# A change to a kernel

A Trainium2 kernel in raw Bass. Each change is traced through the code before it is run; then its result is given, and at the end why.

## The inputs

From the reference program:

~~~python
kernel_name = 'mk_flamingo_gated_d4_seqx_r8_ba4da6'
~~~

The reference program's inputs, by name, type and shape:

~~~text
x: float32 [32, 64, 512]
ctx_4096: float32 [32, 64, 512]
pos_BxS2: int32 [32, 64]
mask_BxSxS2_ik0: int32 [32, 64, 64]
g_xattn: float32 [4]
g_ffn: float32 [4]
L0_xattn_Wq: float32 [512, 512]
L0_xattn_bq: float32 [512]
L0_xattn_Wk: float32 [512, 512]
L0_xattn_bk: float32 [512]
L0_ffn_W_base: float32 [512, 512]
L0_ffn_b_base: float32 [512]
L0_ffn_W_router: float32 [8, 512]
L0_ffn_A_stack: float32 [8, 16, 512]
L0_ffn_B_stack: float32 [8, 512, 16]
L1_xattn_Wq: float32 [64, 64]
L1_xattn_bq: float32 [64]
L1_xattn_Wk: float32 [64, 64]
L1_xattn_bk: float32 [64]
L1_xattn_Wv: float32 [64, 64]
L1_xattn_bv: float32 [64]
L1_xattn_Wo: float32 [64, 64]
L1_xattn_bo: float32 [64]
L1_ffn_base_W: float32 [512, 512]
L1_ffn_base_b: float32 [512]
L1_ffn_router_W: float32 [15, 512]
L1_ffn_router_b: float32 [15]
L1_ffn_A: float32 [8, 16, 512]
L1_ffn_B: float32 [8, 512, 16]
L1_ffn_expert_map: int32 [15]
L2_xattn_Wq_d: float32 [512, 64]
L2_xattn_W_qk: float32 [64, 512]
L2_xattn_Wkv_d: float32 [512, 32]
L2_xattn_Wv_u: float32 [32, 512]
L2_ffn_weight: float32 [512, 512]
L2_ffn_bias: float32 [512]
L2_ffn_gate_w: float32 [8, 512]
L2_ffn_in_channel_scale: float32 [8, 512]
L2_ffn_out_channel_scale: float32 [8, 512]
L3_xattn_Wq: float32 [512, 4096]
L3_xattn_Wk: float32 [512, 1024]
L3_xattn_Wv: float32 [512, 1024]
L3_xattn_Wo: float32 [4096, 512]
L3_ffn_A: float32 [4, 16, 512]
L3_ffn_B: float32 [4, 512, 16]
L3_ffn_Wr: float32 [4, 512]
~~~

## The kernel

This version passes the check below. Parts that the changes do not touch are left out, as marked.

~~~python
from contextlib import ExitStack, contextmanager
import numpy as np
import concourse.bass as bass
from concourse import mybir
F32 = mybir.dt.float32
I32 = mybir.dt.int32
HALF = mybir.dt.bfloat16
BF16 = mybir.dt.bfloat16
ALU = mybir.AluOpType
ACT = mybir.ActivationFunctionType
AX = mybir.AxisListType
P = 128
D = 512
C = D // P
SEQ = 64
# ... lines 16 to 18 left out
QUAD = 4
# ... lines 20 to 29 left out
KV, GROUP, HD = 8, 4, 128
# ... lines 31 to 33 left out
def new_semaphore(nc, w, name):
    handle = w["stack"].enter_context(nc.semaphore(name))
    w["semaphores"].append(handle)
    return handle
# ... lines 38 to 45 left out
def prepare_weights(nc, io, w):
    with ExitStack() as ctx:
        def sb(name, shape, dt=F32):
            return ctx.enter_context(nc.sbuf_tensor("prep_" + name, shape, dt))
        def sem(name):
            return new_semaphore(nc, w, "prep_" + name)
# ... lines 52 to 68 left out
        FIRST = 5 * 16
        block = ctx.enter_context(nc.Block())
        @block.sync
        def _(sp):
# ... lines 73 to 77 left out
            sp.wait_ge(loaded, FIRST)
# ... lines 79 to 91 left out
            for k in range(4):
                for b in range(2):
                    sp.dma_start(w["L1W"][SEQ * b:SEQ * b + SEQ, k, SEQ * b:SEQ * b + SEQ],
                                 io["L1W"][k]).then_inc(direct, 16)
                    sp.dma_start(w["L1b"][SEQ * b:SEQ * b + SEQ, k:k + 1], io["L1b"][k]).then_inc(direct, 16)
            sp.wait_ge(direct, 16 * (9 + 16))
        @block.gpsimd
        def _(pool):
# ... lines 100 to 107 left out
            st.link(pool.affine_select(out=w["ident"][:, :], in_=w["ident"][:, :], compare_op=ALU.not_equal,
                                       fill=1.0, base=0, pattern=[[-1, P]], channel_multiplier=1))
# ... lines 110 to 112 left out
            st.link(pool.affine_select(out=w["quarter"][:, :], in_=w["quarter"][:, :], compare_op=ALU.is_ge,
                                       fill=0.0, base=0, pattern=[[-L2K, 4]], channel_multiplier=1))
            st.link(pool.affine_select(out=w["quarter"][:, :], in_=w["quarter"][:, :], compare_op=ALU.is_ge,
                                       fill=0.0, base=L2K - 1, pattern=[[L2K, 4]], channel_multiplier=-1))
# ... lines 117 to 119 left out
        def _(pe):
            pe.wait_ge(loaded, FIRST)
# ... lines 122 to 139 left out
        def _(act):
            act.wait_ge(loaded, FIRST)
# ... lines 142 to 147 left out
            for k, (name, _) in enumerate(RAW):
                act.wait_ge(loaded, FIRST + 16 * (k + 1))
                act.activation(w[name + "h"][:, :, :], raw[name][:, :, :], ACT.Copy).then_inc(split_high, 1)
        @block.vector
        def _(dve):
# ... lines 153 to 163 left out
            dve.wait_ge(loaded, FIRST + 16 * (len(RAW) + 1))
# ... lines 165 to 169 left out
            dve.wait_ge(loaded, FIRST + 16 * (len(RAW) + 5))
# ... lines 171 to 178 left out
class Banks:
    def __init__(self, nc, ctx, w, prefix, plan, before=()):
        used = sorted({bank for _, bank in plan})
        self.filled = {b: new_semaphore(nc, w, f"{prefix}_filled{b}") for b in used}
        self.drained = {b: new_semaphore(nc, w, f"{prefix}_drained{b}") for b in used}
        self.ps = ctx.enter_context(nc.psum_tensor(f"{prefix}_ps", [P, 8, D], F32))
        self.at, self.uses = {}, [0] * 8
        self.before = [0] * 8
        for step, bank in before:
            self.at[step] = (bank, self.before[bank])
            self.before[bank] += 1
        for step, bank in plan:
            self.at[step] = (bank, self.before[bank] + self.uses[bank])
            self.uses[bank] += 1
    def bank(self, *step):
        return self.ps[:, self.at[step][0], :]
    def wait_free(self, eng, turn, *step):
        b, k = self.at[step]
        eng.wait_ge(self.drained[b], turn * self.uses[b] + k)
    def wait_filled(self, eng, turn, *step):
        b, k = self.at[step]
        eng.wait_ge(self.filled[b], turn * self.uses[b] + (k + 1))
    def wait_drained(self, eng, turn, *step):
        b, k = self.at[step]
        eng.wait_ge(self.drained[b], turn * self.uses[b] + (k + 1))
# ... lines 204 to 207 left out
    def fill(self, ins, *step):
        ins.then_inc(self.filled[self.at[step][0]], 1)
    def drain(self, ins, *step):
        ins.then_inc(self.drained[self.at[step][0]], 1)
class Signal:
    def __init__(self, nc, w, name, per_turn, by=1):
        self.sem, self.per_turn, self.by = new_semaphore(nc, w, name), per_turn, by
    def send(self, ins):
        ins.then_inc(self.sem, self.by)
    def wait(self, eng, turn, k):
        eng.wait_ge(self.sem, turn * (self.per_turn * self.by) + (k + 1) * self.by)
class Steps:
    def __init__(self, eng, sem, per_turn, turn):
        self.eng, self.sem, self.per_turn, self.turn, self.n = eng, sem, per_turn, turn, 0
    def step(self, ins):
        self.n += 1
        ins.then_inc(self.sem, 1)
        return self.n
    def after(self, n, eng=None):
        (eng or self.eng).wait_ge(self.sem, self.turn * self.per_turn + n)
    def link(self, ins):
        self.after(self.step(ins))
    def close(self):
        assert self.n == self.per_turn, ("steps of a turn", self.n)
def three(pe, out, lh, ll, rh, rl, first=True, last=True):
# ... lines 233 to 247 left out
def early_layers(nc, io, w):
    plan = []
# ... lines 250 to 287 left out
    with ExitStack() as ctx:
# ... lines 289 to 298 left out
        nmax, tot, rec = sb("nmax", [P, QUAD]), sb("tot", [P, QUAD]), sb("rec", [P, QUAD])
# ... lines 300 to 334 left out
        banks = Banks(nc, ctx, w, "early", plan)
# ... lines 336 to 359 left out
        dve_step, pads = new_semaphore(nc, w, "early_dve_step"), new_semaphore(nc, w, "early_pads")
        pool_step = new_semaphore(nc, w, "early_pool_step")
# ... lines 362 to 372 left out
        def _(sp):
# ... lines 374 to 437 left out
        def _(pe):
# ... lines 439 to 642 left out
        def _(act):
# ... lines 644 to 648 left out
            def route_exp(turn, f, e, nr):
                step, n = (("route", 0), nr + LORA) if f == 0 else (("route", 1), nr + LORA) if f == 1 else (("gate2",), nr)
                for j in range(QUAD):
                    banks.wait_filled(act, turn, *step, j)
                    banks.drain(act.activation(rh[:, j, 0:n], banks.bank(*step, j)[:, 0:n], ACT.Copy), *step, j)
# ... lines 654 to 657 left out
            def hsT_copy(turn, f):
                for j in range(QUAD):
                    banks.wait_filled(act, turn, "hturn", f, j)
                    banks.drain(act.activation(hsT[:, j, :], banks.bank("hturn", f, j)[:, 0:P], ACT.Copy),
                                "hturn", f, j)
            def y1_copy(turn, j):
                banks.wait_filled(act, turn, "out1", j)
                banks.drain(act.activation(y1[:, j, :], banks.bank("out1", j), ACT.Identity,
                                           bias=w["L1b"][:, 3:4]), "out1", j)
            def attention2_before(turn, j):
# ... lines 668 to 671 left out
                banks.drain(act.activation(qT2[:, s, :, :].rearrange("p m n -> p (m n)"), banks.bank("qup2", j),
                                           ACT.Copy), "qup2", j)
                banks.wait_filled(act, turn, "vup2", j)
                banks.drain(act.activation(v2[:, s, :, :].rearrange("p b n -> p (b n)"), banks.bank("vup2", j),
# ... lines 676 to 678 left out
                flat = s2[:, s, :, :].rearrange("p h k -> p (h k)")
                exp2_ready.send(act.activation(flat, flat, ACT.Exp, scale=float(L2K) ** -0.5))
            def attention2_after(turn, j):
                for half in range(2):
                    banks.wait_filled(act, turn, "prob2", j, half)
                    banks.drain(act.activation(p2T[:, j % 2, 4 * half:4 * half + 4, :].rearrange("p h n -> p (h n)"),
                                               banks.bank("prob2", j, half), ACT.Copy), "prob2", j, half)
            act.wait_ge(pads, 4)
            with act.Fori(0, TURNS) as turn:
# ... lines 688 to 694 left out
                for j in range(QUAD):
                    sm0_ready.wait(act, turn, j)
                    pr0_ready.send(act.activation(pr[:, j, :], sm[:, j, :], ACT.Exp, bias=nmax[:, j:j + 1],
                                                  scale=float(D) ** -0.5, accum_out=tot[:, j:j + 1]))
                for j in range(QUAD):
                    banks.wait_filled(act, turn, "prob0", j)
                    banks.drain(act.activation(prT[:, j, :], banks.bank("prob0", j)[:, 0:P], ACT.Copy), "prob0", j)
# ... lines 702 to 704 left out
                for j in range(QUAD):
                    if j >= 2:
                        qkv_written.wait(act, turn, j - 2)
                    for k, (step, dst, lo) in enumerate((("q1", qs, 0), ("k1", kp, 8), ("v1", vp, 8))):
                        banks.wait_filled(act, turn, step, j)
                        banks.drain(act.activation(dst[:, j % 2, lo:lo + D], banks.bank(step, j), ACT.Identity,
# ... lines 711 to 727 left out
                for j in range(QUAD):
                    banks.wait_filled(act, turn, "turn", 5, j)
                    banks.drain(act.activation(xTf[:, j, :, :].rearrange("p c n -> p (c n)"),
                                               banks.bank("turn", 5, j), ACT.Copy), "turn", 5, j)
                route_exp(turn, 2, e2, E01)
                for j in range(QUAD):
                    banks.wait_filled(act, turn, "gturn", j)
                    banks.drain(act.activation(rT2[:, j, :], banks.bank("gturn", j)[0:E01, 0:P], ACT.Copy),
                                "gturn", j)
                for j in range(QUAD):
                    banks.wait_filled(act, turn, "scale_out", j)
                    banks.drain(act.activation(osb[:, j, :], banks.bank("scale_out", j), ACT.Copy,
                                               scale=w["gates"][:, 6:7]), "scale_out", j)
# ... lines 741 to 743 left out
        def _(pool):
# ... lines 745 to 794 left out
        def _(dve):
            apart = Apart(dve, pads, 4)
            dve.wait_ge(pads, 4)
            with dve.Fori(0, TURNS) as turn:
# ... lines 799 to 819 left out
                def low(layer, n):
                    for j in range(QUAD):
                        xT_high.wait(dve, turn, 4 * n + j)
                        banks.drain(dve.tensor_tensor(xTl[:, j, :, :].rearrange("p c n -> p (c n)"),
# ... lines 824 to 841 left out
                def add_ffn(f, j):
                    banks.wait_filled(dve, turn, "base", f, j)
                    xbias_ready.wait(dve, turn, 4 * f + j)
                    banks.drain(dve.scalar_tensor_tensor(
# ... lines 846 to 849 left out
                for j in range(QUAD):
# ... lines 851 to 853 left out
                    banks.drain(dve.tensor_tensor(aT[:, j % 2, :, :],
# ... lines 855 to 860 left out
                for j in range(QUAD):
                    st.link(row_term(j))
                    banks.drain(dve.scalar_tensor_tensor(
# ... lines 864 to 879 left out
                def add0(j):
# ... lines 881 to 883 left out
                    banks.drain(dve.scalar_tensor_tensor(
# ... lines 885 to 912 left out
                for j in range(QUAD):
                    for h in range(2):
# ... lines 915 to 918 left out
                        ins = dve.tensor_tensor(ee[:, at, :], dots,
                                                mx1[:, at].unsqueeze(2).to_broadcast([P, TP // 2, WIN]), ALU.subtract)
                        banks.drain(ins, "dot1", j, h)
# ... lines 922 to 956 left out
                def attention2_before(j):
# ... lines 958 to 960 left out
                    banks.drain(dve.tensor_tensor(
                        ckv[:, s, :, :, :], low_keys.unsqueeze(2).to_broadcast([P, 2, 4, SEQ]),
                        w["quarter"][:, :].unsqueeze(1).unsqueeze(3).to_broadcast([P, 2, 4, SEQ]), ALU.mult), "low2", j)
                    for half in range(2):
                        heads = slice(8 * half, 8 * half + 8)
                        banks.wait_filled(dve, turn, "score2", j, half)
                        scores = banks.bank("score2", j, half).rearrange("p (h k) -> p h k", k=SEQ)
                        st.link(dve.tensor_reduce(mx2[:, s, heads], scores, AX.X, ALU.max))
                        banks.drain(dve.tensor_tensor(s2[:, s, heads, :], scores,
                                                      mx2[:, s, heads].unsqueeze(2).to_broadcast([P, 8, SEQ]),
                                                      ALU.subtract), "score2", j, half)
                def attention2_after(j):
# ... lines 973 to 976 left out
                    for half in range(2):
# ... lines 978 to 980 left out
                        banks.drain(dve.tensor_tensor(
# ... lines 982 to 1000 left out
                for j in range(QUAD):
                    st.after(got[j])
                    route2_ready.send(dve.tensor_scalar(comb[:, j, :], e2[:, j, :], rec[:, j:j + 1], None, ALU.mult))
                for j in range(QUAD):
                    banks.wait_filled(dve, turn, "scale_in", j)
                    flat = xTf[:, j, :, :].rearrange("p c n -> p (c n)")
                    banks.drain(dve.tensor_tensor(flat, banks.bank("scale_in", j), flat, ALU.mult), "scale_in", j)
                for j in range(QUAD):
                    banks.wait_filled(dve, turn, "sign2", j)
                    banks.drain(dve.tensor_tensor(osb[:, j, :], banks.bank("sign2", j), osb[:, j, :], ALU.mult),
                                "sign2", j)
                for j in range(QUAD):
                    banks.wait_drained(dve, turn, "sign2", j)
                    xbias_ready.wait(dve, turn, 8 + j)
                    x_done.send(dve.tensor_tensor(xq[:, j, :], xq[:, j, :], osb[:, j, :], ALU.add))
                st.close()
def prepare_last(nc, io, w):
    plan = []
    for j in range(QUAD):
        plan.append((("turn", j), j))
    plan += [(("cos",), 4), (("sin",), 5)]
    with ExitStack() as ctx:
# ... lines 1023 to 1029 left out
        mask_raw = sb("mask", [P, TILES, SEQ], I32)
# ... lines 1031 to 1035 left out
        banks = Banks(nc, ctx, w, "pl", plan)
        x_loaded = new_semaphore(nc, w, "pl_x_loaded")
        tables_loaded = new_semaphore(nc, w, "pl_tables_loaded")
        row_ready = new_semaphore(nc, w, "pl_row_ready")
        once = new_semaphore(nc, w, "pl_once")
# ... lines 1041 to 1043 left out
        dve_step = new_semaphore(nc, w, "pl_dve_step")
        pool_step = new_semaphore(nc, w, "pl_pool_step")
# ... lines 1046 to 1048 left out
        def _(sp):
            sp.dma_start(w["X"][:, :, :], io["x_mid"].rearrange("(t p) n -> p t n", p=P)).then_inc(x_loaded, 16)
# ... lines 1051 to 1060 left out
        def _(pool):
            pool.iota(row[:, :], pattern=[[P, C]], base=0, channel_multiplier=1,
                      allow_small_or_imprecise_dtypes=True).then_inc(row_ready, 1)
            with pool.Fori(0, TURNS) as turn:
                for j in range(QUAD):
                    stats_ready.wait(pool, turn, j)
                    pool.tensor_tensor(vare[:, j:j + 1], mv[:, j, 1:2], w["eps"][:, :], ALU.add)\
# ... lines 1068 to 1072 left out
                cT_low.send(pool.tensor_tensor(w["cTl"][:, :, bass.ts(turn, PER)], cT[:, :, :],
                                               w["cTh"][:, :, bass.ts(turn, PER)], ALU.subtract))
        @block.tensor
        def _(pe):
            with pe.Fori(0, TURNS) as turn:
                for j in range(QUAD):
# ... lines 1079 to 1083 left out
                    banks.fill(last, "turn", j)
                for k, step in enumerate(("cos", "sin")):
# ... lines 1086 to 1090 left out
                    banks.fill(last, step)
        @block.scalar
        def _(act):
            with act.Fori(0, TURNS) as turn:
# ... lines 1095 to 1100 left out
                for k, step in enumerate(("cos", "sin")):
                    banks.wait_filled(act, turn, step)
                    banks.drain(act.activation(w[step][:, bass.ts(turn, PER)], banks.bank(step), ACT.Copy), step)
        @block.vector
        def _(dve):
# ... lines 1106 to 1109 left out
            dve.tensor_scalar(wrap[:, :], pos[:, :], 0.0, float(POSITIONS), ALU.is_lt, ALU.mult).then_inc(once, 1)
            dve.wait_ge(once, 2)
            dve.tensor_tensor(pos[:, :], pos[:, :], wrap[:, :], ALU.add).then_inc(once, 1)
            dve.wait_ge(once, 3)
            dve.tensor_scalar(pos[:, :], pos[:, :], 0.0, float(POSITIONS - 1), ALU.max, ALU.min).then_inc(once, 1)
            dve.tensor_scalar(w["mask"][:, :, :], mask_raw[:, :, :], 0.0, MASKED, ALU.is_equal, ALU.mult)
# ... lines 1116 to 1118 left out
            with dve.Fori(0, TURNS) as turn:
                for j in range(QUAD):
                    dve.bn_stats(stats[:, j, :], w["X"][:, bass.ds(turn * QUAD + j, 1), :]).then_inc(dve_step, 1)
# ... lines 1122 to 1129 left out
                for j in range(QUAD):
                    rstd_ready.wait(dve, turn, j)
                    xn_ready.send(dve.tensor_scalar(xn[:, j, :], w["X"][:, bass.ds(turn * QUAD + j, 1), :],
                                                    mv[:, j, 0:1], rstd[:, j:j + 1], ALU.subtract, ALU.mult))
                for j in range(QUAD):
                    xT_high.wait(dve, turn, j)
                    banks.drain(dve.tensor_tensor(w["xTl"][:, :, bass.ts(turn * QUAD + j, P)],
                                                  banks.bank("turn", j).rearrange("p (c n) -> p c n", c=C),
                                                  w["xTh"][:, :, bass.ts(turn * QUAD + j, P)], ALU.subtract),
                                "turn", j)
# ... lines 1140 to 1150 stand in the diff
                plan.append((("v", n), 1))
            plan += [(("even", n, u), 5), (("odd", n, u), 6), (("out", n, u), 7)]
    with ExitStack() as ctx:
        def sb(name, shape, dt=F32):
            return ctx.enter_context(nc.sbuf_tensor("la_" + name, shape, dt))
        def signal(name, per_turn, by=1):
            return Signal(nc, w, "la_" + name, per_turn, by)
        raw_q, raw_kv, raw_o = sb("raw_q", [P, C, GROUP * HD]), sb("raw_kv", [P, 2, C, HD]), sb("raw_o", [P, GROUP, D])
        wqh, wql = sb("wqh", [P, C, GROUP * HD], HALF), sb("wql", [P, C, GROUP * HD], HALF)
        woh, wol = sb("woh", [P, GROUP, D], HALF), sb("wol", [P, GROUP, D], HALF)
        wkvh, wkvl = sb("wkvh", [P, 2, C, HD], HALF), sb("wkvl", [P, 2, C, HD], HALF)
        q, k = sb("q", [P, 2, GROUP, PER]), sb("k", [P, 2, PER])
        straight = sb("straight", [P, 2, PER])
        rot = sb("rot", [P, 2, PER])
        v2 = sb("v2", [P, 2, QUAD, 2, HD])
        s, p, pT = sb("s", [P, 2, GROUP, SEQ]), sb("p", [P, 2, GROUP, SEQ]), sb("pT", [P, 2, 2, P])
        mx, tot, rec = sb("mx", [P, 2, GROUP]), sb("tot", [P, 2, GROUP]), sb("rec", [P, 2, GROUP])
        oTh, oTl = sb("oTh", [P, 2, GROUP, P], HALF), sb("oTl", [P, 2, GROUP, P], HALF)
        banks = Banks(nc, ctx, w, "la", plan, before)
# ... lines 1170 to 1175 stand in the diff
        block = ctx.enter_context(nc.Block())
        def tokens(n):
            return slice(n * PER, (n + 1) * PER)
        PIECES = ["q0", "k", "q1", "q2", "q3", "v"]
        SPLIT_IN = [("q0", "k"), ("q1",), ("q2",), ("q3", "v")]
        def raw_high_low(piece):
            if piece in ("k", "v"):
                i = ("k", "v").index(piece)
# ... lines 1184 to 1194 stand in the diff
                sp.dma_start(raw_q[:, :, :], io["Wq3"].rearrange("(c p) n -> p c n", p=P)[:, :, bass.ts(head, GROUP * HD)])\
                  .then_inc(q_loaded.sem, 16)
                for i, name in enumerate(("Wk3", "Wv3")):
                    sp.dma_start(raw_kv[:, i, :, :],
                                 io[name].rearrange("(c p) n -> p c n", p=P)[:, :, bass.ts(head, HD)])\
                      .then_inc(q_loaded.sem, 16)
            def load_o(head):
                rows = io["Wo3"][bass.ts(head, GROUP * HD), :]
# ... lines 1203 to 1205 left out
            with sp.Fori(0, KV - 1) as turn:
                q_low.wait(sp, turn, len(PIECES) - 1)
                load_qkv(turn + 1)
                o_low.wait(sp, turn, GROUP - 1)
                load_o(turn + 1)
        @block.tensor
        def _(pe):
            def xs(t, n):
                return [t[:, c, tokens(n)] for c in range(C)]
            def next_piece(turn, piece):
                q_low.wait(pe, turn, len(PIECES) + PIECES.index(piece))
            def project_q(turn, step, n, u):
                banks.wait_free(pe, turn, *step)
                cols = slice(u * HD, (u + 1) * HD)
                banks.fill(three(pe, banks.bank(*step), [wqh[:, c, cols] for c in range(C)],
                                 [wql[:, c, cols] for c in range(C)], xs(w["xTh"], n), xs(w["xTl"], n)), *step)
            def project_k(turn, step, n):
                banks.wait_free(pe, turn, *step)
                banks.fill(three(pe, banks.bank(*step), [wkvh[:, 0, c, :] for c in range(C)],
                                 [wkvl[:, 0, c, :] for c in range(C)], xs(w["cTh"], n), xs(w["cTl"], n)), *step)
            def project_v(turn, step, n):
                banks.wait_free(pe, turn, *step)
                for t in range(QUAD):
                    cols = slice(n * PER + t * P, n * PER + (t + 1) * P)
                    last = three(pe, banks.bank(*step)[:, t * HD:(t + 1) * HD],
                                 [w["cTh"][:, c, cols] for c in range(C)], [w["cTl"][:, c, cols] for c in range(C)],
                                 [wkvh[:, 1, c, :] for c in range(C)], [wkvl[:, 1, c, :] for c in range(C)])
                banks.fill(last, *step)
            def out_projection(turn, n, u):
                for half in range(2):
                    banks.wait_drained(pe, turn, ("even", "odd")[half], n, u)
                if (n, u) == (0, 0):
                    o_low.wait(pe, turn, GROUP - 1)
                banks.wait_free(pe, turn, "out", n, u)
# ... lines 1240 to 1251 stand in the diff
                for b in range(2):
                    cols = slice(u * P + b * SEQ, u * P + (b + 1) * SEQ)
# ... lines 1254 to 1264 stand in the diff
                    last = pe.transpose(banks.bank("turn", n, u)[:, hp * P:(hp + 1) * P],
                                        p[:, u % 2, 2 * hp:2 * hp + 2, :].rearrange("p h k -> p (h k)"),
                                        w["ident"][:, :])
# ... lines 1268 to 1277 stand in the diff
                if (n, u) == (0, 0):
                    banks.wait_all_drained(pe, turn, 1)
                elif u == 0:
                    banks.wait_drained(pe, turn, "v", n - 1)
                for half, name in enumerate(("even", "odd")):
                    banks.wait_free(pe, turn, name, n, u)
                    rows = slice(SEQ * half, SEQ * half + SEQ)
                    out = banks.bank(name, n, u)[:, 0:2 * P].rearrange("p (h t) -> p h t", h=2)
                    for b in range(2):
                        cols = slice(SEQ * b, SEQ * b + SEQ)
                        last = pe.matmul(out[:, :, cols], v2[rows, m, u, b, :], pT[rows, u % 2, :, cols],
                                         start=True, stop=True)
                    banks.fill(last, name, n, u)
            def body(turn, more):
                for n in range(QUAD):
                    for u in range(QUAD):
                        unit(turn, n, u, more or n < QUAD - 1)
                if more:
                    next_piece(turn, "v")
# ... lines 1297 to 1307 stand in the diff
        @block.scalar
        def _(act):
# ... lines 1310 to 1315 stand in the diff
                    for b in range(2):
                        src = banks.bank(*step)[SEQ * b:SEQ * b + SEQ, :].rearrange("p (t n) -> p t n", t=QUAD)
                        last = act.activation(v2[SEQ * half:SEQ * half + SEQ, m, :, b, :], src, ACT.Copy)
                banks.drain(last, *step)
# ... lines 1320 to 1328 stand in the diff
                            for h in range(GROUP):
                                o_high.send(act.activation(woh[:, h, :], raw_o[:, h, :], ACT.Copy))
                        banks.wait_filled(act, turn, "turn", n, u)
                        banks.drain(act.activation(pT[:, u % 2, :, :].rearrange("p h k -> p (h k)"),
                                                   banks.bank("turn", n, u)[:, 0:2 * P], ACT.Copy), "turn", n, u)
                        if n < QUAD - 1 and u == QUAD - 1:
                            copy_v(turn, ("v", n), (n + 1) % 2)
                        for half, name in enumerate(("even", "odd")):
# ... lines 1337 to 1339 left out
                                banks.bank(name, n, u)[:, 0:2 * P].rearrange("p (h t) -> p h t", h=2), ACT.Copy))
                        if more and n == QUAD - 2:
                            if u == 0:
                                q_loaded.wait(act, turn, 1)
# ... lines 1344 to 1351 stand in the diff
            q_loaded.wait(act, 0, 0)
# ... lines 1353 to 1358 stand in the diff
        @block.gpsimd
        def _(pool):
            def add_rotation(turn, step, slot, dst):
                banks.wait_drained(pool, turn, *step)
                rope_sum.send(pool.tensor_tensor(dst, straight[:, slot, :], rot[:, slot, :], ALU.add))
            def low_of(turn, first, piece):
# ... lines 1365 to 1395 stand in the diff
        @block.vector
        def _(dve):
            def rotate(turn, k_at, slot, step, n):
                if k_at >= 2:
                    rope_sum.wait(dve, turn, k_at - 2)
                banks.wait_filled(dve, turn, *step)
                src = banks.bank(*step)
                dve.tensor_tensor(straight[:, slot, :], src, w["cos"][:, tokens(n)], ALU.mult)
# ... lines 1404 to 1409 stand in the diff
                    mine = [t[:, u % 2, :, :].rearrange("p (a b) t -> p a b t", b=2)[:, :, half, :] for t in (oTl, oTh)]
                    banks.drain(dve.tensor_tensor(
                        mine[0], banks.bank(name, n, u)[:, 0:2 * P].rearrange("p (h t) -> p h t", h=2), mine[1],
                        ALU.subtract), name, n, u)
            def add_out(turn, n, u):
                banks.wait_filled(dve, turn, "out", n, u)
                tile = w["X"][:, n * QUAD + u, :]
                banks.drain(dve.scalar_tensor_tensor(out=tile, in0=banks.bank("out", n, u),
                                                     scalar=w["gates"][:, 3:4], in1=tile, op0=ALU.mult, op1=ALU.add),
                            "out", n, u)
            def body(turn, more):
                st = Steps(dve, dve_step, LAST_STEPS, turn)
                banks.wait_all_drained(dve, turn, 7)
                for n in range(QUAD):
                    for u in range(QUAD):
# ... lines 1425 to 1453 stand in the diff
def last_ffn(nc, io, w):
    plan = [(("turn", j), j % 2) for j in range(QUAD)]
    plan += [(("route", j), 2 + j % 2) for j in range(QUAD)]
    for j in range(QUAD):
        plan += [(("hturn", j), j % 2), (("out", j), 4 + j)]
    with ExitStack() as ctx:
# ... lines 1460 to 1472 left out
        nmax, tot, rec = sb("nmax", [P, QUAD]), sb("tot", [P, QUAD]), sb("rec", [P, QUAD])
        hs, hsT = sb("hs", [P, QUAD, LORA3]), sb("hsT", [LORA3, QUAD, P])
        banks = Banks(nc, ctx, w, "lf", plan)
# ... lines 1476 to 1478 left out
        dve_step = new_semaphore(nc, w, "lf_dve_step")
        pool_step = new_semaphore(nc, w, "lf_pool_step")
        pads = new_semaphore(nc, w, "lf_pads")
        block = ctx.enter_context(nc.Block())
        @block.sync
        def _(sp):
# ... lines 1485 to 1490 left out
        def _(pool):
# ... lines 1492 to 1494 left out
            with pool.Fori(0, TURNS) as turn:
                for j in range(QUAD):
                    stats_ready.wait(pool, turn, j)
                    pool.tensor_tensor(vare[:, j:j + 1], mv[:, j, 1:2], w["eps"][:, :], ALU.add)\
# ... lines 1499 to 1503 left out
        def _(pe):
            apart = Apart(pe, pads, 3)
            with pe.Fori(0, TURNS) as turn:
                for j in range(QUAD):
# ... lines 1508 to 1512 left out
                    banks.fill(last, "turn", j)
                for j in range(QUAD):
                    banks.wait_drained(pe, turn, "turn", j)
                    banks.wait_free(pe, turn, "route", j)
                    banks.fill(three(pe, banks.bank("route", j)[:, 0:R3 + LORA3],
# ... lines 1518 to 1520 left out
                for j in range(QUAD):
                    hs_ready.wait(pe, turn, j)
                    banks.wait_free(apart, turn, "hturn", j)
                    banks.fill(pe.transpose(banks.bank("hturn", j)[0:LORA3, 0:P], hs[:, j, :], w["ident"][:, :]),
# ... lines 1525 to 1527 left out
                    banks.fill(pe.matmul(banks.bank("out", j), hsT[:, j, :], w["B3"][:, :], start=True, stop=True),
                               "out", j)
        @block.scalar
        def _(act):
            act.wait_ge(pads, 3)
            with act.Fori(0, TURNS) as turn:
# ... lines 1534 to 1537 left out
                for j in range(QUAD):
                    banks.wait_filled(act, turn, "route", j)
                    banks.drain(act.activation(rh[:, j, :], banks.bank("route", j)[:, 0:R3 + LORA3], ACT.Copy),
                                "route", j)
                for j in range(QUAD):
                    logit_ready.wait(act, turn, j)
                    expo_ready.send(act.activation(e[:, j, 0:R3], rh[:, j, 0:R3], ACT.Exp, bias=nmax[:, j:j + 1]))
                for j in range(QUAD):
                    banks.wait_filled(act, turn, "hturn", j)
                    banks.drain(act.activation(hsT[:, j, :], banks.bank("hturn", j)[0:LORA3, 0:P], ACT.Copy),
                                "hturn", j)
        @block.vector
        def _(dve):
            apart = Apart(dve, pads, 3)
            dve.wait_ge(pads, 3)
            with dve.Fori(0, TURNS) as turn:
                st = Steps(dve, dve_step, FFN_STEPS, turn)
# ... lines 1555 to 1561 left out
                def x_of(j):
                    return w["X"][:, bass.ds(turn * QUAD + j, 1), :]
# ... lines 1564 to 1567 left out
                for j in range(QUAD):
                    rstd_ready.wait(dve, turn, j)
                    xn_ready.send(dve.tensor_scalar(xn[:, j, :], x_of(j), mv[:, j, 0:1], rstd[:, j:j + 1],
                                                    ALU.subtract, ALU.mult))
                for j in range(QUAD):
                    xT_high.wait(dve, turn, j)
                    banks.drain(dve.tensor_tensor(xTl[:, j, :, :].rearrange("p c n -> p (c n)"),
                                                  banks.bank("turn", j),
                                                  xTh[:, j, :, :].rearrange("p c n -> p (c n)"), ALU.subtract),
                                "turn", j)
                for j in range(QUAD):
                    banks.wait_drained(dve, turn, "route", j)
                    logit_ready.send(dve.tensor_reduce(nmax[:, j:j + 1], rh[:, j, 0:R3], AX.X, ALU.max, negate=True))
# ... lines 1581 to 1585 left out
                each(lambda j: dve.tensor_tensor(tot[:, j:j + 1], top8[:, j, 0:1], top8[:, j, 1:2], ALU.add), got)
                got = each(lambda j: dve.tensor_copy(pick[:, j, 0:2], top8[:, j, 0:2]), got)
                got = each(lambda j: dve.reciprocal(rec[:, j:j + 1], tot[:, j:j + 1]), got)
# ... lines 1589 to 1599 left out
                for j in range(QUAD):
                    banks.wait_filled(dve, turn, "out", j)
                    dve.wait_ge(stored.sem, turn * (QUAD * 16))
                    banks.drain(dve.scalar_tensor_tensor(
# ... lines 1604 to 1692 left out
~~~

## The check

Each version is built for the chip and then run in the instruction-level simulator with its race detector on. The run must end, and the outputs must be finite and agree with the reference within bounds. A version can fail by a data race, a semaphore race, a deadlock, NaN or inf, wrong values, a read of memory that it has not written, or a refusal by the build. The simulator fills memory that was never written with NaN and refuses most reads of bytes that still belong to an earlier tile. The race detector takes semaphore waits and drains, with what follows from them, as order. Queue order serves between TensorE's matmuls and transposes, except in the row-tile case below; on another engine it does not order a compute instruction's write after an earlier compute instruction's read, whatever the distance. It also counts as data races, when nothing orders them, two engines on one PSUM bank and 32-partition quadrant, reads included; two matmuls from different row tiles of one tiling mode into one bank and quadrant; and two Pool instructions in which different Q7 cores both read or both write the same 16 partitions, the cores being counted from each operand's start partition. A wait on an engine's compute instruction covers its earlier compute instructions. Most reads of SBUF or PSUM bytes last written under another tensor's name are refused, padding included.

## Change 1, to the kernel above

~~~diff
--- before.py
+++ after.py
@@ -1140,11 +1140,11 @@
 def last_attention(nc, io, w):
     PER = QUAD * P
     before = [(("q", "first", 0), 0), (("k", "first"), 1), (("q", "first", 1), 0), (("q", "first", 2), 1),
-              (("q", "first", 3), 0), (("v", "first"), 1)]
+              (("q", "first", 3), 0), (("q", "first", 4), 1), (("v", "first"), 1), (("score", "first"), 2)]
     plan = []
     for n in range(QUAD):
         for u in range(QUAD):
-            plan += [(("score", n, u), 2 + u % 2), (("q", n, u), (0, 0, 1, 0)[u]), (("turn", n, u), 4)]
+            plan += [(("score", n, u), 2 + (u + 1) % 2), (("q", n, u), (0, 1, 0, 0)[u]), (("turn", n, u), 4)]
             if u == 0:
                 plan.append((("k", n), 1))
             if u == QUAD - 1:
@@ -1170,6 +1170,7 @@
         q_loaded, o_loaded = signal("q_loaded", 1, 48), signal("o_loaded", 1, 16)
         q_high, q_low, o_high, o_low = signal("q_high", 6), signal("q_low", 6), signal("o_high", 4), signal("o_low", 4)
         rope_sum = signal("rope_sum", 20)
+        first_step = new_semaphore(nc, w, "la_first_step")
         exp_ready, rec_ready, p_ready = signal("exp_ready", 16), signal("rec_ready", 16), signal("p_ready", 16)
         oT_high = signal("oT_high", 32)
         dve_step = new_semaphore(nc, w, "la_dve_step")
@@ -1184,11 +1185,16 @@
                 return raw_kv[:, i, :, :], wkvh[:, i, :, :], wkvl[:, i, :, :]
             cols = slice(int(piece[1]) * HD, (int(piece[1]) + 1) * HD)
             return raw_q[:, :, cols], wqh[:, :, cols], wql[:, :, cols]
-        ROTATIONS = [("q", 0), ("k", None), ("q", 1), ("q", 2), ("q", 3)]
-        ROTATED_IN = [(0,), (1, 2), (3,), (4,)]
-        def use_of(n, i):
-            kind, u = ROTATIONS[i]
-            return (kind, n) if kind == "k" else (kind, n, u)
+        FIRST = [(("q", "first", 0), 0, 0), (("k", "first"), None, 0), (("q", "first", 1), 1, 0),
+                 (("q", "first", 2), 2, 0), (("q", "first", 3), 3, 0), (("q", "first", 4), 0, 1)]
+        def projections(n, u, more):
+            if u == QUAD - 1:
+                found = [(5 * n + 4, ("q", n, u), 0, n + 2)]
+            else:
+                found = [(5 * n + u + 1, ("q", n, u), u + 1, n + 1)]
+            if u == 0:
+                found.insert(0, (5 * n, ("k", n), None, n + 1))
+            return [(i, place, which, step % QUAD) for i, place, which, step in found if more or step < QUAD]
         @block.sync
         def _(sp):
             def load_qkv(head):
@@ -1240,12 +1246,10 @@
                 banks.fill(three(pe, banks.bank("out", n, u), [oTh[:, u % 2, h, :] for h in range(GROUP)],
                                  [oTl[:, u % 2, h, :] for h in range(GROUP)], [woh[:, h, :] for h in range(GROUP)],
                                  [wol[:, h, :] for h in range(GROUP)]), "out", n, u)
-            def unit(turn, n, u, more):
+            def scores(turn, place, n, u):
                 m = n % 2
-                if u == 0:
-                    rope_sum.wait(pe, turn, 5 * n + 4)
-                banks.wait_free(pe, turn, "score", n, u)
-                out = banks.bank("score", n, u)[:, 0:GROUP * SEQ]
+                banks.wait_free(pe, turn, *place)
+                out = banks.bank(*place)[:, 0:GROUP * SEQ]
                 pe.matmul(out, w["identh"][:, :],
                           w["mask"][:, n * QUAD + u, :].unsqueeze(1).to_broadcast([P, GROUP, SEQ]),
                           start=True, stop=True, skip_group_check=True)
@@ -1254,11 +1258,21 @@
                     for h in range(GROUP):
                         last = pe.matmul(out[SEQ * b:SEQ * b + SEQ, h * SEQ:(h + 1) * SEQ], q[:, m, h, cols],
                                          k[:, m, cols], start=False, stop=True, skip_group_check=True)
-                banks.fill(last, "score", n, u)
-                if more:
-                    if n == QUAD - 1:
-                        next_piece(turn, f"q{u}")
-                    project_q(turn, ("q", n, u), (n + 1) % QUAD, u)
+                banks.fill(last, *place)
+            def unit(turn, n, u, more):
+                m = n % 2
+                if more or (n, u) != (QUAD - 1, QUAD - 1):
+                    if u == QUAD - 1:
+                        rope_sum.wait(pe, turn, len(FIRST) + 5 * n + 3)
+                    following = (QUAD * n + u + 1) % (QUAD * QUAD)
+                    scores(turn, ("score", n, u), following // QUAD, following % QUAD)
+                for _, place, which, step in projections(n, u, more):
+                    if n == QUAD - 1 or (n, u) == (QUAD - 2, QUAD - 1):
+                        next_piece(turn, "k" if which is None else f"q{which}")
+                    if which is None:
+                        project_k(turn, place, step)
+                    else:
+                        project_q(turn, place, step, which)
                 p_ready.wait(pe, turn, QUAD * n + u)
                 banks.wait_free(pe, turn, "turn", n, u)
                 for hp in range(2):
@@ -1268,10 +1282,6 @@
                 banks.fill(last, "turn", n, u)
                 if (n, u) != (0, 0):
                     out_projection(turn, n if u else n - 1, (u - 1) % QUAD)
-                if more and u == 0:
-                    if n == QUAD - 1:
-                        next_piece(turn, "k")
-                    project_k(turn, ("k", n), (n + 1) % QUAD)
                 if more and u == QUAD - 1 and n < QUAD - 1:
                     project_v(turn, ("v", n), (n + 1) % QUAD)
                 banks.wait_drained(pe, turn, "turn", n, u)
@@ -1297,11 +1307,14 @@
                     project_v(turn, ("v", QUAD - 1), 0)
                 out_projection(turn, QUAD - 1, QUAD - 1)
             q_low.wait(pe, 0, len(PIECES) - 1)
-            project_q(0, ("q", "first", 0), 0, 0)
-            project_k(0, ("k", "first"), 0)
-            for u in range(1, QUAD):
-                project_q(0, ("q", "first", u), 0, u)
+            for place, which, step in FIRST:
+                if which is None:
+                    project_k(0, place, step)
+                else:
+                    project_q(0, place, step, which)
             project_v(0, ("v", "first"), 0)
+            rope_sum.wait(pe, 0, 4)
+            scores(0, ("score", "first"), 0, 0)
             with pe.Fori(0, KV - 1) as turn:
                 body(turn, True)
             body(KV - 1, False)
@@ -1310,6 +1323,10 @@
             def high_of(piece):
                 raw, high, _ = raw_high_low(piece)
                 q_high.send(act.activation(high, raw, ACT.Copy))
+            def exponentials(turn, place, slot):
+                flat = s[:, slot, :, :].rearrange("p h k -> p (h k)")
+                banks.wait_drained(act, turn, *place)
+                exp_ready.send(act.activation(flat, flat, ACT.Exp, scale=float(HD) ** -0.5))
             def copy_v(turn, step, m):
                 banks.wait_filled(act, turn, *step)
                 for half in range(2):
@@ -1320,9 +1337,8 @@
             def body(turn, more):
                 for n in range(QUAD):
                     for u in range(QUAD):
-                        flat = s[:, u % 2, :, :].rearrange("p h k -> p (h k)")
-                        banks.wait_drained(act, turn, "score", n, u)
-                        exp_ready.send(act.activation(flat, flat, ACT.Exp, scale=float(HD) ** -0.5))
+                        if more or (n, u) != (QUAD - 1, QUAD - 1):
+                            exponentials(turn, ("score", n, u), (u + 1) % 2)
                         if (n, u) == (0, 0):
                             o_loaded.wait(act, turn, 0)
                             banks.wait_all_filled(act, turn, 7)
@@ -1344,8 +1360,10 @@
                             for piece in SPLIT_IN[u]:
                                 if piece in ("k", "v"):
                                     banks.wait_filled(act, turn, piece, n)
+                                elif piece == "q0":
+                                    banks.wait_filled(act, turn, "q", n - 1, QUAD - 1)
                                 else:
-                                    banks.wait_filled(act, turn, "q", n, u)
+                                    banks.wait_filled(act, turn, "q", n, int(piece[1]) - 1)
                                 high_of(piece)
                 if more:
                     copy_v(turn, ("v", QUAD - 1), 0)
@@ -1353,6 +1371,7 @@
             for piece in PIECES:
                 high_of(piece)
             copy_v(0, ("v", "first"), 0)
+            exponentials(0, ("score", "first"), 0)
             with act.Fori(0, KV - 1) as turn:
                 body(turn, True)
             body(KV - 1, False)
@@ -1365,31 +1384,33 @@
                 q_high.wait(pool, turn, first + PIECES.index(piece))
                 raw, high, low = raw_high_low(piece)
                 q_low.send(pool.tensor_tensor(low, raw, high, ALU.subtract))
-            def rotated(i, m):
-                kind, u = ROTATIONS[i]
-                return k[:, m, :] if kind == "k" else q[:, m, u, :]
+            def rotated(which, step):
+                return k[:, step % 2, :] if which is None else q[:, step % 2, which, :]
+            def divide(turn, i, slot):
+                rec_ready.wait(pool, turn, i)
+                p_ready.send(pool.tensor_tensor(p[:, slot, :, :], s[:, slot, :, :],
+                                                rec[:, slot, :].unsqueeze(2).to_broadcast([P, GROUP, SEQ]),
+                                                ALU.mult))
             def body(turn, more):
                 for n in range(QUAD):
                     for u in range(QUAD):
-                        rec_ready.wait(pool, turn, QUAD * n + u)
-                        p_ready.send(pool.tensor_tensor(p[:, u % 2, :, :], s[:, u % 2, :, :],
-                                                        rec[:, u % 2, :].unsqueeze(2).to_broadcast([P, GROUP, SEQ]),
-                                                        ALU.mult))
+                        if more or (n, u) != (QUAD - 1, QUAD - 1):
+                            divide(turn, QUAD * n + u + 1, (u + 1) % 2)
                         if (n, u) == (0, 0):
                             for h in range(GROUP):
                                 o_high.wait(pool, turn, h)
                                 o_low.send(pool.tensor_tensor(wol[:, h, :], raw_o[:, h, :], woh[:, h, :],
                                                               ALU.subtract))
-                        if more or n < QUAD - 1:
-                            for i in ROTATED_IN[u]:
-                                add_rotation(turn, use_of(n, i), (5 * n + i + 5) % 2, rotated(i, (n + 1) % 2))
-                            if more and n == QUAD - 2:
-                                for piece in SPLIT_IN[u]:
-                                    low_of(turn, len(PIECES), piece)
+                        for i, place, which, step in projections(n, u, more):
+                            add_rotation(turn, place, (len(FIRST) + i) % 2, rotated(which, step))
+                        if more and n == QUAD - 2:
+                            for piece in SPLIT_IN[u]:
+                                low_of(turn, len(PIECES), piece)
             for piece in PIECES:
                 low_of(0, 0, piece)
-            for i in range(5):
-                add_rotation(0, use_of("first", i), i % 2, rotated(i, 0))
+            for i, (place, which, step) in enumerate(FIRST):
+                add_rotation(0, place, i % 2, rotated(which, step))
+            divide(0, 0, 0)
             with pool.Fori(0, KV - 1) as turn:
                 body(turn, True)
             body(KV - 1, False)
@@ -1404,6 +1425,16 @@
                 dve.tensor_tensor(rot[0:64, slot, :], src[64:128, :], w["sin"][64:128, tokens(n)], ALU.mult)
                 banks.drain(dve.tensor_tensor(rot[64:128, slot, :], src[0:64, :], w["sin"][0:64, tokens(n)],
                                               ALU.mult), *step)
+            def softmax(turn, st, place, slot, i):
+                banks.wait_filled(dve, turn, *place)
+                scores = banks.bank(*place)[:, 0:GROUP * SEQ].rearrange("p (h k) -> p h k", k=SEQ)
+                st.link(dve.tensor_reduce(mx[:, slot, :], scores, AX.X, ALU.max))
+                banks.drain(dve.tensor_tensor(s[:, slot, :, :], scores,
+                                              mx[:, slot, :].unsqueeze(2).to_broadcast([P, GROUP, SEQ]),
+                                              ALU.subtract), *place)
+                exp_ready.wait(dve, turn, i)
+                st.link(dve.tensor_reduce(tot[:, slot, :], s[:, slot, :, :], AX.X, ALU.add))
+                rec_ready.send(dve.reciprocal(rec[:, slot, :], tot[:, slot, :]))
             def lows(turn, n, u):
                 for half, name in enumerate(("even", "odd")):
                     oT_high.wait(dve, turn, 2 * (QUAD * n + u) + half)
@@ -1425,29 +1456,19 @@
                         if (n, u) != (0, 0):
                             prev = (n, u - 1) if u else (n - 1, QUAD - 1)
                             lows(turn, *prev)
-                        slot = u % 2
-                        banks.wait_filled(dve, turn, "score", n, u)
-                        scores = banks.bank("score", n, u)[:, 0:GROUP * SEQ].rearrange("p (h k) -> p h k", k=SEQ)
-                        st.link(dve.tensor_reduce(mx[:, slot, :], scores, AX.X, ALU.max))
-                        banks.drain(dve.tensor_tensor(s[:, slot, :, :], scores,
-                                                      mx[:, slot, :].unsqueeze(2).to_broadcast([P, GROUP, SEQ]),
-                                                      ALU.subtract), "score", n, u)
-                        exp_ready.wait(dve, turn, QUAD * n + u)
-                        st.link(dve.tensor_reduce(tot[:, slot, :], s[:, slot, :, :], AX.X, ALU.add))
-                        rec_ready.send(dve.reciprocal(rec[:, slot, :], tot[:, slot, :]))
-                        some = more or n < QUAD - 1
-                        turns = ROTATED_IN[u] if some else ()
-                        for i in turns:
-                            if i == 1 and (n, u) != (0, 0):
-                                add_out(turn, *prev)
-                            rotate(turn, 5 * n + i + 5, (5 * n + i + 5) % 2, use_of(n, i), (n + 1) % QUAD)
-                        if (n, u) != (0, 0) and 1 not in turns:
+                        if more or (n, u) != (QUAD - 1, QUAD - 1):
+                            softmax(turn, st, ("score", n, u), (u + 1) % 2, QUAD * n + u + 1)
+                        for i, place, _, step in projections(n, u, more):
+                            rotate(turn, len(FIRST) + i, (len(FIRST) + i) % 2, place, step)
+                        if (n, u) != (0, 0):
                             add_out(turn, *prev)
                 lows(turn, QUAD - 1, QUAD - 1)
                 add_out(turn, QUAD - 1, QUAD - 1)
-                st.close()
-            for i in range(5):
-                rotate(0, i, i % 2, use_of("first", i), 0)
+                if more:
+                    st.close()
+            for i, (place, _, step) in enumerate(FIRST):
+                rotate(0, i, i % 2, place, step)
+            softmax(0, Steps(dve, first_step, 2, 0), ("score", "first"), 0, 0)
             with dve.Fori(0, KV - 1) as turn:
                 body(turn, True)
             body(KV - 1, False)
~~~

### Trace

1. Hunks in order.
   - `before` gains ("q","first",4) on bank 1 and ("score","first") on bank 2. Scores move to bank `2 + (u + 1) % 2`, and q banks become (0,1,0,0).
   - A semaphore `la_first_step` is added.
   - `ROTATIONS`/`ROTATED_IN`/`use_of` give way to `FIRST` (6 entries) and `projections(n, u, more)`.
   - TensorE: `scores` is split out and runs one unit ahead. `unit` loops over `projections`. `project_k` moves up. The prologue adds a rope wait and the first scores.
   - ScalarE: `exponentials` helper, one unit ahead; the waits before splits are re-aimed.
   - Pool: `divide` helper one ahead, rotations taken from `projections`.
   - VectorE: `softmax` helper one ahead, rotations from `projections`, `st.close()` only if `more`.

2. Bank order. Does the plan match issue order on banks 0 and 1? For one n the plan gives bank 0: q(n,0), q(n,2), q(n,3), and bank 1: k(n), q(n,1), v(n). `unit` issues k(n) then q(n,0) at u=0 (`found.insert(0, ...)`), q(n,1) at u=1, q(n,2) at u=2, q(n,3) at u=3, then v(n). The orders agree. The prologue uses bank 0 three times (first 0, 1, 3) and bank 1 four times (k, first 2, first 4, v), so in turn 0 q(0,0) waits for 3 drains and k(0) for 4, which match.

3. Score banks. First is bank 2, use 0. (0,0) goes to bank 3, (0,1) to bank 2 with index 1, and so on, eight uses each per turn. `wait_free` for (0,1) asks `drained[2] >= 1`, sent by the first softmax. The alternation holds across turns, since (3,3) uses bank 2 for the next head's unit (0,0) and the next (0,0) uses bank 3.

4. Signals of 16 per turn. The prologue sends exp, rec and p once each. In turn t, VectorE waits exp for `QUAD * n + u + 1`, value 16t+4n+u+2; ScalarE has by then sent 1+16t+4n+u+1, the same. TensorE's `p_ready.wait(pe, turn, QUAD * n + u)` at (0,0) of turn 0 asks for 1, which the prologue divide gives.

5. `rope_sum`, 20 per turn, 6 up front. Units give i = 5n, 5n+1 (u=0), 5n+2, 5n+3, 5n+4: twenty in a full turn. Before scores of (n+1,0), TensorE waits `len(FIRST) + 5 * n + 3`. In turn 0, n=0 that is value 10: six prologue sums plus i=0..3, thus k and q1..q3 of step 1, with q0 of step 1 from `FIRST[5]`. Prologue scores wait 5, covering k and q0..q3 of step 0. Both cover their reads.

6. Could the early q0 rotation overwrite q still in use? q(n,3) writes `q[:, n % 2, 0, :]` for step n+2. The last reader, scores of (n,3), is issued in unit (n,2), ahead of the projection in unit (n,3). Pool writes after `wait_drained`, VectorE's drain follows the filled semaphore, and the semaphore sits on the later matmul. TensorE matmuls complete in program order, as the Trainium skill's TensorE page states, so the write is ordered after the reads.

7. p slots. Pool writes `p[:, (u+1) % 2]` in unit (n,u); its former reader is the transpose of unit (n,u-1). The chain is rec, from softmax, after `lows(prev)`, which waits `oT_high`, from copies of even/odd, which follow that transpose on TensorE. The slot is free.

8. Weight splits in a middle trip, turn 0, n=2. u=0: ScalarE waits q(1,3) filled, the last use of the old q0 weights, and k(2); u=1: q(2,0), the q1 projection; u=2: q(2,1); u=3: q(2,2) and v(2). Each wait names the last reader. TensorE at (2,3) calls `next_piece(turn, "q0")`: q_low value 6·0+6+0+1 = 7. Pool sends the prologue's 6 and then q0 at (2,0), the 7th. That wait is met.

9. The last turn: do all engines filter the projections alike? `body(KV - 1, False)` runs with turn 7. Pool and VectorE pass the body's own `more`, False. For (2,3) `found` is `(14, ("q", 2, 3), 0, 4)`; `if more or step < QUAD` drops it, since 4 < 4 is false. ScalarE does no splits, since its `if more and n == QUAD - 2` is false.

10. TensorE differs. Its body, outside every changed line, still calls `unit(turn, n, u, more or n < QUAD - 1)`. At n=2 in turn 7 that argument is `False or 2 < 3`, True. So inside `unit`, `projections(2, 3, True)` returns the entry with step 0. The filter, which meant the body's `more`, lets it through.

11. What happens there? The condition `(n, u) == (QUAD - 2, QUAD - 1)` holds and `which` is 0, so `next_piece(7, "q0")` runs: `q_low.wait(pe, turn, len(PIECES) + PIECES.index(piece))`, that is 7·6 + (6+0+1) = 49 (the signal has per_turn 6, by 1).

12. How many `q_low` increments exist? Pool sends 6 in the prologue, and 6 in each turn where `more` is True: seven turns, 0..6 (`Fori(0, KV - 1)`, KV = 8). Total 6 + 42 = 48. In turn 7 `low_of` is not reached. `q_low.send` is the only incrementer printed, and the semaphore is made by `signal` for it alone. 49 is never reached.

13. Consequence: TensorE's queue stops in turn 7 at unit (2,3), before its `p_ready` wait, transpose and even/odd matmuls. ScalarE waits for turn(2,3) filled, VectorE for `oT_high` of that unit, and the final output additions never come. Could the old code meet this? Its q(n,u) for n=2 projected step 3 and `next_piece` ran only at n == QUAD - 1, where `unit` received False. The new early q0 is the first projection at n=2 that belongs to the next head.

14. Remaining places. Steps count in turn 7: fifteen softmaxes, 30 links, and `st.close()` is skipped there. The prologue `Steps(dve, first_step, 2, 0)` has exactly two links. `wait_all_drained` and `LAST_STEPS` are defined in left-out lines, and nothing here rests on them. At n=3, turn 7, `unit` gets False, so the projections are empty on TensorE as elsewhere.

15. Weighing: banks, signals and reuse hold through turns 0 to 6. The mismatch of step 10 is met on every schedule in the last turn, with a wait for 49 against 48 increments. No race or wrong value is met earlier in the traced code. The forecast is a run that never ends.

Verdict before the run: it deadlocks (chance of passing: 3 in 100).

### Result

The version deadlocked.

~~~text
DeadlockException: Deadlock detected!
simulate(): machine quiescent with 32 timeline(s) still parked — deadlock:
  core 0 I-6872: parked on SemWait { wait: SyncWait { sync_type: semaphore, id: 223, ant_name: Some("la_q_low"), wait_mode: sem_ge_imm, wait_value: Some(49), wait_reg: None }, receive_overhead_ns: 12 }
  core 0 I-7481: parked on SemWait { wait: SyncWait { sync_type: semaphore, id: 208, ant_name: Some("la_filled4"), wait_mode: sem_ge_imm, wait_value: Some(124), wait_reg: None }, receive_overhead_ns: 8 }
  core 0 I-7793: parked on SemWait { wait: SyncWait { sync_type: semaphore, id: 229, ant_name: Some("la_rec_ready"), wait_mode: sem_ge_imm, wait_value: Some(126), wait_reg: None }, receive_overhead_ns: 35 }
[cut]
~~~

## Trying a fix

Step 10 found it: `unit` receives True at n=2 of turn 7, so TensorE parks on `la_q_low` for 49. The `la_filled4` 124 and `la_rec_ready` 126 waits follow. `unit` needs the body's own `more`, and `project_v`, which relied on the widened flag, must still run.

~~~diff
--- before.py
+++ after.py
@@ -1283,5 +1283,5 @@
                 if (n, u) != (0, 0):
                     out_projection(turn, n if u else n - 1, (u - 1) % QUAD)
-                if more and u == QUAD - 1 and n < QUAD - 1:
+                if u == QUAD - 1 and n < QUAD - 1:
                     project_v(turn, ("v", n), (n + 1) % QUAD)
                 banks.wait_drained(pe, turn, "turn", n, u)
@@ -1302,5 +1302,5 @@
                 for n in range(QUAD):
                     for u in range(QUAD):
-                        unit(turn, n, u, more or n < QUAD - 1)
+                        unit(turn, n, u, more)
                 if more:
                     next_piece(turn, "v")
~~~

In turn 7 TensorE now drops `("q", 2, 3)` as Pool and VectorE do, so no wait for 49 is issued. Scores still run through (3,3), and its rope wait for 160 meets 6 + 140 + 14 sums. `project_v` keeps its three uses in that turn. Turns 0 to 6 issue the same instructions as before. The remaining risk is a race or wrong value that the deadlock hid; the slot chains traced make that unlikely. Chance of passing: 90 in 100.

The patched version passed the check.

The run confirms that the patched version ends and agrees with the reference; it was not run on a chip. The patch cures the fault by handing TensorE the flag that Pool and VectorE already use. It adds no wait and gives up no part of the change: scores still run one unit ahead, and q0 is still projected early. The two hunks were tested only together.

## Why change 1 failed

The rule comes from the code and the message: a wait for more increments than are ever sent cannot end. In the kernel before the change, `unit` ran `next_piece` only at `n == QUAD - 1`, where the widened flag was False in the last turn. A chip would hang too, since the Trainium skill's page on debugging hangs names unsatisfiable semaphore waits as a cause.

The trace in hindsight. The forecast was right. Steps 9 to 12 decided it, and they hold.

Step 13 is false in one place: "VectorE for `oT_high` of that unit". By the code VectorE is parked earlier, at `add_out(turn, *prev)` in unit (2,3), waiting for "out" of (2,2). TensorE issues `out_projection` for (2,2) only after the transpose of unit (2,3), which it never reaches. Pool's wait for 126 fits this: the softmax issued in unit (2,3) brings `la_rec_ready` to 125, and the one issued in unit (3,0) has not run. VectorE's own park is not in the printed part of the message.

Step 14 mentions the left-out `wait_all_drained` and `LAST_STEPS`, but rests nothing on them.

To carry over. When one filter function replaces conditions on several engines, check that its calls select the same entries on each engine: here TensorE's caller widened `more` to `more or n < QUAD - 1`, and the filter then kept an entry that Pool and VectorE dropped. Then count the increments against the waits in the last turn.
